# A change to a kernel

A Trainium2 kernel in raw Bass. Each change is traced through the code before it is run; then its result is given, and at the end why.

## The inputs

From the reference program:

~~~python
kernel_name = 'mk_flamingo_gated_d4_seqx_r8_8bc4fb'
~~~

The reference program's inputs, by name, type and shape:

~~~text
x: float32 [16, 128, 256]
ctx_2048: float32 [16, 128, 256]
g_xattn: float32 [4]
g_ffn: float32 [4]
L0_xattn_ssm_kernel: float32 [16, 256]
L0_xattn_D: float32 [16]
L0_ffn_router_w: float32 [64, 256]
L0_ffn_gate_up_proj: float32 [64, 128, 256]
L0_ffn_down_proj: float32 [64, 256, 64]
L0_ffn_shared_gate_w: float32 [64, 256]
L0_ffn_shared_up_w: float32 [64, 256]
L0_ffn_shared_down_w: float32 [256, 64]
L0_ffn_shared_expert_gate_w: float32 [1, 256]
L1_xattn_Wq: float32 [256, 256]
L1_xattn_Wk: float32 [256, 256]
L1_xattn_Wv: float32 [256, 256]
L1_ffn_router_w: float32 [256, 8]
L1_ffn_w1: float32 [8, 256, 1024]
L1_ffn_w2: float32 [8, 512, 256]
L1_ffn_w_gate: float32 [256, 1024]
L1_ffn_w_up: float32 [256, 1024]
L1_ffn_w_down: float32 [1024, 256]
L2_xattn_Wq: float32 [256, 256]
L2_xattn_bq: float32 [256]
L2_xattn_Wkv: float32 [256, 512]
L2_xattn_bkv: float32 [512]
L2_xattn_Wp: float32 [256, 256]
L2_xattn_bp: float32 [256]
L2_ffn_W1: float32 [1024, 256]
L2_ffn_b1: float32 [1024]
L2_ffn_W2: float32 [256, 1024]
L2_ffn_b2: float32 [256]
L2_ffn_s_act1: float32 [1]
L2_ffn_s_act2: float32 [1]
L3_ffn_w1: float32 [1024, 256]
L3_ffn_w2: float32 [256, 1024]
~~~

## The kernel

This version passes the check below. Parts that the changes do not touch are left out, as marked.

~~~python
from contextlib import ExitStack, contextmanager
import numpy as np
import concourse.bass as bass
from concourse import mybir
STOP = 8
START = 0
F32 = mybir.dt.float32
F16 = mybir.dt.float16
BF16 = mybir.dt.bfloat16
ALU = mybir.AluOpType
ACT = mybir.ActivationFunctionType
AXX = mybir.AxisListType.X
P = 128
# ... lines 14 to 16 left out
T = NB * P
# ... lines 18 to 22 left out
    def sb(n, shape, dt=F32):
        return ctx.enter_context(nc.sbuf_tensor(n, shape, dt))
# ... lines 25 to 92 left out
def long_convolution(nc, sh, sems, ctx_flip, ctxT_flip, ssm_pad, ssm_D):
    NH, HD = 16, 8
    W = D + P
    HG = 2
    NG = NH // HG
    R = 3 * HD
    with ExitStack() as ctx:
        def sb(n, shape, dt=F32):
            return ctx.enter_context(nc.sbuf_tensor("conv_" + n, shape, dt))
# ... lines 102 to 124 left out
        with nc.Block() as block:
            @block.sync
            def _(sp):
# ... lines 128 to 137 left out
                with sp.Fori(0, NB // 2) as pair:
                    for par in range(2):
                        b = pair * 2 + par
                        sp.wait_ge(s_S, b * NG + NG)
# ... lines 142 to 153 left out
            def _(pool):
# ... lines 155 to 160 left out
                with pool.Fori(0, NB // 2) as pair:
                    for par in range(2):
                        b = pair * 2 + par
                        pool.wait_ge(s_Y, b * NG + NG)
# ... lines 165 to 169 left out
            def _(dve):
# ... lines 171 to 185 left out
                with dve.Fori(0, NB // 2) as pair:
                    for par in range(2):
                        b = pair * 2 + par
                        for g in range(NG):
                            k = b * NG + g
                            dve.wait_ge(s_S, k + 2 * NG + 1)
                            dve.wait_ge(s_Y, k + 2 * NG - 1)
                            nc.vector.tensor_tensor(A[:, g % 2, :, :], S[:, g % 2, :, 0:W],
                                                    toep[:, g * HG:(g + 1) * HG, :], ALU.mult).then_inc(s_A, 1)
                        dve.wait_ge(s_Y, b * NG + 3 * NG)
# ... lines 196 to 198 left out
            def _(pe):
                pe.sem_inc(s_S, 2 * NG)
                pe.sem_inc(s_Y, 2 * NG)
                def scores(b, par, g):
                    k = b * NG + g
                    pe.wait_ge(s_A, k + 1)
                    for i in range(HG):
                        h = g * HG + i
                        nc.tensor.matmul(S[:, g % 2, i, 0:D], kst[:, par, h, 0:P], qst[:, par, h, :], start=True, stop=True)
                        last = nc.tensor.matmul(S[:, g % 2, i, D:W], kst[:, par, h, P:D], qst[:, par, h, P:D], start=True, stop=True)
                    last.then_inc(s_S, 1)
                def values(b, par, g):
                    pe.wait_ge(s_A, b * NG + g + 3)
                    for i in range(HG):
                        h = g * HG + i
                        nc.tensor.matmul(Y[:, par, 0:D], vpad[:, par, 0, h, :], A[:, g % 2, i, 0:D], start=h == 0, stop=False)
                        last = nc.tensor.matmul(Y[:, par, P:D], vpad[:, par, 1, h, :], A[:, g % 2, i, D:W], start=False, stop=h == NH - 1)
                    last.then_inc(s_Y, 1)
                with pe.Fori(0, NB // 2) as pair:
                    for par in range(2):
                        b = pair * 2 + par
                        pe.wait_ge(s_stack[par], pair * 96 + 96)
                        scores(b, par, 0)
                        pe.wait_ge(s_vpad, b * 2 + 2)
                        pe.wait_ge(s_res, b + 1)
                        for g in range(NG):
                            if g + 1 < NG:
                                scores(b, par, g + 1)
                            values(b, par, g)
# ... lines 228 to 248 left out
    def transposes(self, slot, par):
        return self.TP[:, slot, par, 0:2 * KT * P].rearrange("p (a k c) -> p a k c", a=2, k=KT)
# ... lines 251 to 329 left out
class ExpertWeights:
    def __init__(self, nc, ctx, sh, m, w, name):
# ... lines 332 to 334 left out
        self.s_hi, self.s_lo = (nc.alloc_semaphore(name=f"{name}_{x}") for x in ("hi", "lo"))
# ... lines 336 to 359 left out
def route(nc, sh, m, hT, load, router, weights_T, name):
    NE = m.experts
    NR = 65 if m is MOE0 else NE
    NL = NE + 8
    first, rest_of = range(0, load.n // 3), range(load.n // 3, load.n)
    with ExitStack() as ctx:
        def sb(n, shape, dt=F32):
            return ctx.enter_context(nc.sbuf_tensor(f"{name}_{n}", shape, dt))
        def sem(n):
            return nc.alloc_semaphore(name=f"{name}_{n}")
        rw = sb("rw", [P, KT, NR])
        rwp = sb("rwp", [P, 2, KT, NR], F16)
# ... lines 372 to 388 left out
        with nc.Block() as block:
# ... lines 390 to 410 left out
            def _(pe):
# ... lines 412 to 414 left out
                with pe.Fori(0, NB) as t:
                    i = 0
                    for a, b in PRODUCTS:
                        for k in range(KT):
                            last = nc.tensor.matmul(LP[:, bass.ds(t, 1), 0:NR], sh.hT[:, a, k, bass.ds(t * P, P)], rwp[:, b, k, :],
# ... lines 420 to 467 left out
def experts(nc, sems, sh, m, weights_T, gate, name):
# ... lines 469 to 472 left out
    with ExitStack() as ctx:
        def sb(n, shape, dt=F32):
            return ctx.enter_context(nc.sbuf_tensor(f"{name}_{n}", shape, dt))
# ... lines 476 to 483 left out
        G = ctx.enter_context(nc.psum_tensor(name + "_G", [P, 2, CT], F32))
        U = ctx.enter_context(nc.psum_tensor(name + "_U", [P, 2, CT], F32))
        O = ctx.enter_context(nc.psum_tensor(name + "_O", [P, CT // P, D], F32))
        s_wb, s_G, s_U, s_sg, s_t1, s_a, s_hi, s_lo, s_O = map(sems2, ("wb", "G", "U", "sg", "t1", "a", "hi", "lo", "O"))
        s_res = nc.alloc_semaphore(name=name + "_res")
# ... lines 489 to 495 left out
        with nc.Block() as block:
# ... lines 497 to 506 left out
            def _(act):
                def step(f, u, n):
# ... lines 509 to 511 left out
                    act.wait_ge(s_O[u], n + 1)
# ... lines 513 to 518 left out
            def _(dve):
# ... lines 520 to 533 left out
                with dve.Fori(0, NC) as c:
                    steps(dve, c, step)
                    u = (NF - 1) % 2
                    dve.wait_ge(s_O[u], (c + 1) * uses[u] + 1)
# ... lines 538 to 541 left out
            def _(pe):
# ... lines 543 to 552 left out
                def down(f, u, n):
# ... lines 554 to 559 left out
                    last.then_inc(s_O[u], 1)
                pe.sem_inc(s_O[0], 1)
                pe.sem_inc(s_O[1], 1)
# ... lines 563 to 581 left out
class LoadSplit:
    def __init__(self, nc, ctx, items, name):
        self.nc, self.items = nc, items
        self.s_load = [nc.alloc_semaphore(name=f"{name}_load{i}") for i in range(len(items))]
        self.s_hi = nc.alloc_semaphore(name=name + "_hi")
# ... lines 587 to 592 left out
            act.wait_ge(s_load, 16)
            self.nc.scalar.activation(dst[:, 0, :], stage[:, :], ACT.Copy).then_inc(self.s_hi, 1)
    def vector(self, dve):
        for i, (stage, (dst, _)) in enumerate(zip(self.stages, self.items)):
            dve.wait_ge(self.s_hi, i + 1)
            self.nc.vector.tensor_tensor(dst[:, 1, :], stage[:, :], dst[:, 0, :], ALU.subtract)
    def tensor(self, pe):
        pass
def rms_attention(nc, sems, sh, ctxT, weights, gate):
    NH, HD = 32, 8
    SLOT = 32
    GH = P // SLOT
    NG = NH // GH
    HE = HD + 1
    with ExitStack() as ctx:
        def sb(n, shape, dt=F32):
            return ctx.enter_context(nc.sbuf_tensor("rms_" + n, shape, dt))
        def sem(n):
            return nc.alloc_semaphore(name="rms_" + n)
        qk = sb("qk", [P, NB, 2, NH, HD])
        vf = sb("vf", [P, NB, NH, HD])
        vx = sb("vx", [P, NB, NH, 2, HE], F16)
        ss = sb("ss", [P, NB, 2 * NH])
        rs = sb("rs", [P, NB, 2 * NH])
        with ExitStack() as inner:
            cT = inner.enter_context(nc.sbuf_tensor("rms_cT", [P, 2, KT * T], F16))
            wq, wk, wv = (inner.enter_context(nc.sbuf_tensor(f"rms_{x}", [P, 2, KT * D], F16)) for x in ("wq", "wk", "wv"))
            with ExitStack() as head:
                norm = Layernorm(nc, head, sh, "rms_ln")
                items = [(cT, ctxT), (wq, weights["q"]), (wk, weights["k"]), (wv, weights["v"])]
                run(nc, Transposed(nc, head, sh, "rms_hT", norm), LoadSplit(nc, head, items, "rms_load"))
            sq = inner.enter_context(nc.sbuf_tensor("rms_sq", [P, 2, 2 * D], F32))
            QK = inner.enter_context(nc.psum_tensor("rms_QK", [P, 2, 2, D], F32))
            V = inner.enter_context(nc.psum_tensor("rms_V", [P, 2, 512], F32))
            s_mm, s_sq, s_ev, s_v, s_qk = map(sem, ("mm", "sq", "red", "v", "qk"))
            with nc.Block() as block:
                @block.tensor
                def _(pe):
                    with pe.Fori(0, NB // 2) as pair:
                        for par in range(2):
                            t = pair * 2 + par
                            pe.wait_ge(s_v, t + 1)
                            pe.wait_ge(s_qk, t + 1)
                            for out, x, w in ((QK[:, par, 0, :], None, wq), (QK[:, par, 1, :], cT, wk), (V[:, par, 0:D], cT, wv)):
                                i = 0
                                for a, b in PRODUCTS:
                                    for k in range(KT):
                                        lhs = sh.hT[:, a, k, bass.ds(t * P, P)] if x is None else x[:, a, bass.ds(t * P + k * T, P)]
                                        last = nc.tensor.matmul(out, lhs, w[:, b, k * D:(k + 1) * D], start=i == 0, stop=i == 5)
                                        i += 1
                            last.then_inc(s_mm, 1)
                @block.scalar
                def _(act):
                    act.sem_inc(s_v, 2)
                    with act.Fori(0, NB // 2) as pair:
                        for par in range(2):
                            t = pair * 2 + par
                            act.wait_ge(s_qk, t + 3)
                            act.wait_ge(s_ev, t + 1)
                            nc.scalar.activation(sq[:, par, :], qk[:, t, :, :, :].rearrange("p s h d -> p (s h d)"), ACT.Square).then_inc(s_sq, 1)
                            act.wait_ge(s_mm, t + 1)
                            nc.scalar.activation(vf[:, t, :, :], V[:, par, 0:D].rearrange("p (h d) -> p h d", d=HD),
                                                 ACT.Copy).then_inc(s_v, 1)
                @block.vector
                def _(dve):
                    dve.sem_inc(s_ev, 2)
                    dve.sem_inc(s_qk, 2)
                    with dve.Fori(0, NB // 2) as pair:
                        for par in range(2):
                            t = pair * 2 + par
                            dve.wait_ge(s_mm, t + 1)
                            copy_indexed(nc, qk[:, t, :, :, :], QK[:, par, :, :]).then_inc(s_qk, 1)
                            dve.wait_ge(s_sq, t + 1)
                            nc.vector.reduce_sum(ss[:, t, :], sq[:, par, :].rearrange("p (g d) -> p g d", d=HD),
                                                 axis=AXX).then_inc(s_ev, 1)
        s_root, s_rs = sem("root"), sem("rs")
        eps6 = sb("eps6", [P, 1])
        s_eps = sem("eps")
        s_n = sem("n")
        qs = sb("qs", [P, 2, NH, SLOT], F16)
# ... lines 673 to 680 stand in the diff
        on = sb("on", [P, 2, NH, HD])
        NR = 4
        TQ = ctx.enter_context(nc.psum_tensor("rms_TQ", [P, NG, P], F16))
        TK = ctx.enter_context(nc.psum_tensor("rms_TK", [P, NG, P], F16))
        S = ctx.enter_context(nc.psum_tensor("rms_S", [P, 2, 2, NG // 2, P], F32))
        O = ctx.enter_context(nc.psum_tensor("rms_O", [P, 2, 512], F32))
        s_hi, s_lo, s_TQ, s_TK, s_qT, s_kT, s_S, s_E, s_El, s_vh, s_vl, s_O, s_osum, s_inv, s_on, s_res = map(sem, (
            "hi", "lo", "TQ", "TK", "qT", "kT", "S", "E", "El", "vh", "vl", "O", "osum", "inv", "on", "res"))
        with nc.Block() as block:
            @block.tensor
# ... lines 691 to 697 stand in the diff
                        pe.wait_ge(read, t + 1)
                        for g in range(NG):
                            last = nc.tensor.transpose(out[:, g, :], st[:, par, g * GH:(g + 1) * GH, :].rearrange("p h s -> p (h s)"), sh.identh[:, :])
                        last.then_inc(done, 1)
                def scores(t, par, r):
                    if r == 0:
                        pe.wait_ge(s_qT, t + 2)
                        pe.wait_ge(s_kT, t + 2)
                    pe.wait_ge(s_E, t * NR + r + 1)
                    for i in range(NG // 2):
                        for jj in range(2):
                            g, j = r // 2 * (NG // 2) + i, r % 2 * 2 + jj
                            last = nc.tensor.matmul(S[:, r % 2, jj, i, :], kT[j * SLOT:(j + 1) * SLOT, par, g, :],
                                                    qT[j * SLOT:(j + 1) * SLOT, par, g, :], start=True, stop=True,
                                                    skip_group_check=True)
                    last.then_inc(s_S, 1)
                def values(t, par, r):
                    if r == 0:
                        pe.wait_ge(s_osum, t + 1)
                    pe.wait_ge(s_El, t * NR + r + 1)
                    for i in range(NG // 2):
# ... lines 719 to 742 stand in the diff
                tile(NB - 2, 0, False)
                tile(NB - 1, 1, True)
            @block.scalar
            def _(act):
                act.sem_inc(s_E, 2)
                act.sem_inc(s_qT, 1)
                nc.scalar.activation(vx[:, :, :, 0, 0:HD], vf[:, :, :, :], ACT.Copy).then_inc(s_vh, 1)
                act.wait_ge(s_eps, 1)
                nc.scalar.activation(rs[:, :, :], ss[:, :, :], ACT.Sqrt, bias=eps6[:, 0:1], scale=1.0 / HD).then_inc(s_root, 1)
                def queries(t, par):
                    act.wait_ge(s_TQ, t + 1)
                    act.wait_ge(s_S, t * NR + NR)
                    nc.scalar.activation(qT[:, par, :, :], TQ[:, :, :], ACT.Copy).then_inc(s_qT, 1)
# ... lines 756 to 772 stand in the diff
                tile(NB - 2, 0, False)
                tile(NB - 1, 1, True)
            @block.vector
            def _(dve):
                dve.sem_inc(s_kT, 1)
                dve.sem_inc(s_osum, 1)
                nc.vector.memset(lift[:, :], float(np.log(1024.0)))
                nc.vector.memset(eps6[:, :], 1e-6).then_inc(s_eps, 1)
                nc.vector.memset(vx[:, :, :, 0, HD:HE], 1.0)
                nc.vector.memset(vx[:, :, :, 1, HD:HE], 0.0)
                dve.wait_ge(s_vh, 1)
                nc.vector.tensor_tensor(vx[:, :, :, 1, 0:HD], vf[:, :, :, :], vx[:, :, :, 0, 0:HD], ALU.subtract).then_inc(s_vl, 1)
                nc.vector.memset(qs[:, :, :, :], 0.0)
                nc.vector.memset(ks[:, :, :, :], 0.0).then_inc(s_n, 1)
                dve.wait_ge(s_root, 1)
                nc.vector.reciprocal(ss[:, :, :], rs[:, :, :]).then_inc(s_rs, 1)
                dve.wait_ge(s_rs, 1)
                def stacks(t, par):
                    x = qk[:, t, :, :, :].rearrange("p s h d -> p (s h) d")
                    nc.vector.tensor_tensor(x, x, ss[:, t, :].unsqueeze(2).to_broadcast([P, 2 * NH, HD]), ALU.mult).then_inc(s_n, 1)
                    dve.wait_ge(s_n, t + 2)
                    dve.wait_ge(s_TK, t + 1)
                    for side, st, second in ((0, qs, 1), (1, ks, 2)):
                        for slot in (0, second):
                            last = copy_indexed(nc, st[:, par, :, slot * HD:(slot + 1) * HD], qk[:, t, side, :, :])
                    last.then_inc(s_hi, 1)
                    dve.wait_ge(s_hi, t + 1)
                    nc.vector.tensor_tensor(qs[:, par, :, 2 * HD:3 * HD], qk[:, t, 0, :, :], qs[:, par, :, 0:HD], ALU.subtract)
# ... lines 801 to 807 stand in the diff
                                            osum[:, :, :].rearrange("p (b h) d -> p b h d", b=2), ALU.add).then_inc(s_osum, 1)
                    dve.wait_ge(s_osum, t + 2)
                    nc.vector.reciprocal(inv[:, par, :], osum[:, :, HD]).then_inc(s_inv, 1)
                    dve.wait_ge(s_inv, t + 1)
                    nc.vector.tensor_tensor(on[:, par, :, :], osum[:, :, 0:HD], inv[:, par, :].unsqueeze(2).to_broadcast([P, NH, HD]),
                                            ALU.mult).then_inc(s_on, 1)
                    dve.wait_ge(s_on, 2 * t + 2)
                    nc.vector.scalar_tensor_tensor(out=sh.X[:, t, :], in0=on[:, par, :, :].rearrange("p h d -> p (h d)"),
                                                   scalar=gate, in1=sh.X[:, t, :], op0=ALU.mult, op1=ALU.add).then_inc(s_res, 1)
                def keys(t, par):
                    dve.wait_ge(s_TK, t + 3)
                    dve.wait_ge(s_S, t * NR + NR)
# ... lines 820 to 840 stand in the diff
                tile(NB - 2, 0, False)
                tile(NB - 1, 1, True)
MAGIC = 1.5 * 2.0 ** 23
def transpose_tiles(nc, sems, name, groups, source, target, ident):
    s_T, s_even, s_odd = (nc.alloc_semaphore(name=f"{name}_{n}") for n in ("T", "even", "odd"))
    with ExitStack() as ctx:
        TP = ctx.enter_context(nc.psum_tensor(name + "_TP", [P, 2, 4, P], F32))
        with nc.Block() as block:
            @block.scalar
            def _(act):
                act.sem_inc(s_even, 1)
                with act.Fori(0, NB // 2) as pair:
                    act.wait_ge(s_T, pair * 2 + 1)
                    nc.scalar.activation(target(pair * 2), TP[:, 0, 0:groups, :], ACT.Copy).then_inc(s_even, 1)
            @block.vector
            def _(dve):
                dve.sem_inc(s_odd, 1)
                with dve.Fori(0, NB // 2) as pair:
                    dve.wait_ge(s_T, pair * 2 + 2)
                    copy_indexed(nc, target(pair * 2 + 1), TP[:, 1, 0:groups, :]).then_inc(s_odd, 1)
            @block.tensor
            def _(pe):
                with pe.Fori(0, NB // 2) as pair:
                    for par in range(2):
                        pe.wait_ge((s_even, s_odd)[par], pair + 1)
                        for g in range(groups):
                            last = nc.tensor.matmul(TP[:, par, g, :], source(g, pair * 2 + par), ident, start=True, stop=True)
                        last.then_inc(s_T, 1)
def project(nc, sems, name, parts, weights, evacuate):
    s_mm, s_ev = (nc.alloc_semaphore(name=f"{name}_{n}") for n in ("mm", "ev"))
    with ExitStack() as ctx:
        Q = ctx.enter_context(nc.psum_tensor(name + "_Q", [P, 2, 512], F32))
        with nc.Block() as block:
            @block.tensor
            def _(pe):
                with pe.Fori(0, NB // 2) as pair:
                    for par in range(2):
                        t = pair * 2 + par
                        pe.wait_ge(s_ev, t + 1)
                        i = 0
                        for a, b in PRODUCTS:
                            for k in range(KT):
                                last = nc.tensor.matmul(Q[:, par, 0:D], parts(a, k, t), weights[:, b, k * D:(k + 1) * D],
                                                        start=i == 0, stop=i == 5)
                                i += 1
                        last.then_inc(s_mm, 1)
            @block.vector
            def _(dve):
                dve.sem_inc(s_ev, 2)
                with dve.Fori(0, NB // 2) as pair:
                    for par in range(2):
                        t = pair * 2 + par
                        dve.wait_ge(s_mm, t + 1)
                        evacuate(dve, t, Q[:, par, 0:D]).then_inc(s_ev, 1)
def quantised_attention(nc, sems, sh, a, gate):
    NH, HD = 16, 16
    SLOT = 2 * HD
    GH = P // SLOT
    NG = NH // GH
    HALF = T // 2
    KB = HALF // P
    LN255 = float(np.log(255.0))
    with ExitStack() as ctx:
        def sb(n, shape, dt=F32, where=ctx):
            return where.enter_context(nc.sbuf_tensor("qa_" + n, shape, dt))
        def sem(n):
            return nc.alloc_semaphore(name="qa_" + n)
        qT = sb("qT", [P, NG, T], F16)
        kT = sb("kT", [P, NG, T], F16)
        V = sb("V", [P, NB, D], BF16)
        neg_sq = sb("neg_sq", [P, NB, NH])
        sq = sb("sq", [P, NB, NH])
        svb = sb("svb", [P, D])
        bias = sb("bias", [P, 3, D])
        bv = sb("bv", [P, KT])
        wp = sb("wp", [P, 2, KT * D], F16)
        with ExitStack() as inner:
            cT = sb("cT", [P, 2, KT * T], F16, inner)
            wq, wk, wv = (sb(x, [P, 2, KT * D], F16, inner) for x in ("wq", "wk", "wv"))
            with ExitStack() as head:
# ... lines 921 to 942 left out
            def quantise(side):
# ... lines 944 to 973 left out
                transpose_tiles(nc, sems, "qaT" + side, NG,
# ... lines 975 to 1039 left out
        qb = sb("qb", [P, 2, NG // 2, P], F16)
# ... lines 1041 to 1050 left out
        with ExitStack() as pctx:
# ... lines 1052 to 1054 left out
            O = pctx.enter_context(nc.psum_tensor("qa_O", [P, NH * HD], F32))
# ... lines 1056 to 1065 left out
            with nc.Block() as block:
# ... lines 1067 to 1073 left out
                def _(pe):
                    pe.sem_inc(s_Sb, NH)
                    def scores(h, out, first):
                        g, j = h // GH, h % GH
                        rows = slice(j * SLOT, (j + 1) * SLOT)
                        for c in range(0, HALF, 512):
                            last = nc.tensor.matmul(out[:, c:c + 512], qb[rows, g // 2, g % 2, :],
                                                    kT[rows, g, first + c:first + c + 512], start=True, stop=True)
                        return last
                    def transposes(h, half):
                        for b in range(KB):
                            last = nc.tensor.transpose(TP[:, b, :], pb[:, h % 4, half, b, :], sh.ident16[:, :])
                        return last
                    def step(i, tile):
                        if (t := tile(1)) is not None:
                            h = (i - 1) % NH
                            pe.wait_ge(s_Eb, t * NH + h + 1)
                            scores(h, Sb, HALF).then_inc(s_Sb, 1)
# ... lines 1092 to 1096 left out
                        if (t := tile(0)) is not None:
# ... lines 1098 to 1101 left out
                            scores(h, Sa[:, h % 2, :], 0).then_inc(s_Sa, 1)
# ... lines 1103 to 1120 left out
                def _(act):
                    act.sem_inc(s_Ea, 2)
                    act.sem_inc(s_Eb, 1)
                    def exponential(t, h, half, scores):
                        return nc.scalar.activation(e16[:, h % 2, half, :], scores, ACT.Exp, bias=nb[:, h % 2:h % 2 + 1],
# ... lines 1126 to 1206 left out
def quantised_ffn(nc, sems, sh, a, gate):
# ... lines 1208 to 1210 left out
    with ExitStack() as ctx:
        def sb(n, shape, dt=F32, where=ctx):
            return where.enter_context(nc.sbuf_tensor("qf_" + n, shape, dt))
# ... lines 1214 to 1288 left out
        O = ctx.enter_context(nc.psum_tensor("qf_O", [P, 2, 2, D], F32))
        s_H, s_r, s_z, s_hq, s_O, s_res = map(sem, ("H", "r", "z", "hq", "O", "res"))
        with nc.Block() as block:
            @block.tensor
            def _(pe):
# ... lines 1294 to 1300 left out
                pe.sem_inc(s_O, 4)
                with pe.Fori(0, T // CT // 2) as pair:
                    for par in range(2):
# ... lines 1304 to 1307 left out
                        for bank in range(2):
# ... lines 1309 to 1314 left out
                            last.then_inc(s_O, 1)
# ... lines 1316 to 1327 left out
            def _(dve):
                dve.sem_inc(s_z, 2)
                dve.sem_inc(s_res, 2)
                def outputs(ch):
                    for bank in range(2):
                        dve.wait_ge(s_O, 2 * ch + bank + 5)
# ... lines 1334 to 1336 left out
                with dve.Fori(0, T // CT // 2) as pair:
                    for par in range(2):
                        ch = pair * 2 + par
                        dve.wait_ge(s_O, 2 * ch + 2)
# ... lines 1341 to 1347 left out
def causal_attention(nc, sems, sh, a, gate):
    NH, HD = 16, 16
    SLOT = 64
    NG = NH // 2
    HE = HD + 1
    SCALE = float(HD) ** -0.5
    LIFT = float(np.log(4096.0))
    with ExitStack() as ctx:
        def sb(n, shape, dt=F32):
            return ctx.enter_context(nc.sbuf_tensor("ca_" + n, shape, dt))
# ... lines 1358 to 1360 left out
        vx = sb("vx", [P, 2, NB, NH, HE], F16)
# ... lines 1362 to 1366 left out
        qT = sb("qT", [P, 2, NG, P], F16)
        kT = sb("kT", [P, 2, NG, P], F16)
# ... lines 1369 to 1371 left out
        E = sb("E", [P, 2, 8, P])
# ... lines 1373 to 1376 left out
        TQ = ctx.enter_context(nc.psum_tensor("ca_TQ", [P, NG, P], F16))
        ET = ctx.enter_context(nc.psum_tensor("ca_ET", [P, 8, P], F32))
        O = ctx.enter_context(nc.psum_tensor("ca_O", [P, 512], F32))
        s_load, s_set, s_set1, s_mask, s_vx, s_qlo, s_klo, s_hi, s_khi, s_T, s_tr, s_S, s_m, s_d, s_E, s_ET, s_eh, s_el, s_V, s_inv, s_on, s_res = map(sem, (
            "load", "set", "set1", "mask", "vx", "qlo", "klo", "hi", "khi", "T", "tr", "S", "m", "d", "E", "ET", "eh", "el", "V", "inv", "on", "res"))
# ... lines 1382 to 1388 left out
        with nc.Block() as block:
# ... lines 1390 to 1413 left out
            def _(pe):
# ... lines 1415 to 1420 left out
                def scores(t, par, r):
                    n = t * 2 + r
                    pe.wait_ge(s_d, n + 1)
                    for j in range(2):
                        nc.tensor.matmul(S[:, r, j, :, :], sh.ident16[:, :], mask[:, :, :], start=True, stop=False, skip_group_check=True)
                    for i in range(4):
                        for j in range(2):
                            rows = slice(j * SLOT, (j + 1) * SLOT)
                            last = nc.tensor.matmul(S[:, r, j, i, :], qT[rows, par, r * 4 + i, :], kT[rows, par, r * 4 + i, :],
                                                    start=False, stop=True, skip_group_check=True)
                    last.then_inc(s_S, 1)
                def transposes(t, par, side):
                    stack, ready = ((qs, s_qlo), (ks, s_klo))[side]
                    pe.wait_ge(ready, t + 1)
                    pe.wait_ge(s_tr, 2 * t + side + 1)
                    for g in range(NG):
                        last = nc.tensor.transpose(TQ[:, g, :], stack[:, par, 2 * g:2 * g + 2, :].rearrange("p h s -> p (h s)"), sh.identh[:, :])
                    last.then_inc(s_T, 1)
                def exponentials(t, r):
                    n = t * 2 + r
                    pe.wait_ge(s_E, n + 3)
                    pe.wait_ge(s_el, n + 1)
                    for i in range(8):
                        last = nc.tensor.transpose(ET[:, i, :], E[:, r, i, :], sh.ident[:, :])
                    last.then_inc(s_ET, 1)
                def values(t, r):
                    pe.wait_ge(s_el, t * 2 + r + 2)
                    if r == 0:
                        pe.wait_ge(s_res, t + 1)
                    for i in range(8):
                        h = (r * 4 + i % 4) * 2 + i // 4
                        for n, (e, v) in enumerate(PRODUCTS):
                            last = nc.tensor.matmul(O[:, h * HE:(h + 1) * HE], eT[:, r, e, i, :], vx[:, v, t, h, :],
                                                    start=n == 0, stop=n == 2, skip_group_check=True)
                    last.then_inc(s_V, 1)
                def tile(t, par, ahead):
                    exponentials(t, 0)
                    if ahead >= 1:
                        pe.wait_ge(s_tr, 2 * t + 5)
                        scores(t + 1, 1 - par, 0)
                        scores(t + 1, 1 - par, 1)
                    exponentials(t, 1)
                    values(t, 0)
                    if ahead == 2:
                        transposes(t + 2, par, 0)
                    values(t, 1)
# ... lines 1467 to 1471 left out
                for r in range(2):
                    scores(0, 0, r)
# ... lines 1474 to 1477 left out
            def _(act):
# ... lines 1479 to 1482 left out
                nc.scalar.activation(vx[:, 0, :, :, 0:HD].rearrange("p t h d -> p (t h) d"),
# ... lines 1484 to 1492 left out
                def exponentials(t):
                    for r in range(2):
                        n = t * 2 + r
                        act.wait_ge(s_d, n + 3)
                        act.wait_ge(s_ET, n + 1)
                        nc.scalar.activation(E[:, r, :, :], d[:, r, :, :, :].rearrange("p a b c -> p (a b) c"), ACT.Exp,
                                             bias=lift[:, 0:1], scale=SCALE).then_inc(s_E, 1)
                def tile(t, par, ahead):
# ... lines 1501 to 1505 left out
                    if ahead >= 1:
                        exponentials(t + 1)
# ... lines 1508 to 1510 left out
                exponentials(0)
# ... lines 1512 to 1514 left out
            def _(dve):
# ... lines 1516 to 1521 left out
                nc.vector.memset(vx[:, 0, :, :, HD:HE], 1.0)
                nc.vector.memset(vx[:, 1, :, :, HD:HE], 0.0).then_inc(s_set1, 1)
                dve.wait_ge(s_vx, 1)
                nc.vector.tensor_tensor(vx[:, 1, :, :, 0:HD].rearrange("p t h d -> p (t h) d"),
                                        cx[:, :, :].rearrange("p t (h d) -> p (t h) d", d=HD),
                                        vx[:, 0, :, :, 0:HD].rearrange("p t h d -> p (t h) d"), ALU.subtract).then_inc(s_set1, 1)
# ... lines 1528 to 1536 left out
                def output(t):
                    o = O[:, 0:NH * HE].rearrange("p (h d) -> p h d", d=HE)
# ... lines 1539 to 1568 left out
def ternary_ffn(nc, sems, sh, a, gate):
    F = 1024
    NF = F // P
    with ExitStack() as ctx:
        def sb(n, shape, dt=F32, where=ctx):
            return where.enter_context(nc.sbuf_tensor("tf_" + n, shape, dt))
# ... lines 1575 to 1653 left out
        O = ctx.enter_context(nc.psum_tensor("tf_O", [P, 2, 512], F32))
        s_H, s_h, s_g, s_c, s_gi, s_T, s_gT, s_O, s_tmp, s_res = map(sem, ("H", "h", "g", "chain2", "gi", "T", "gT", "O", "tmp", "res"))
        with nc.Block() as block:
            @block.tensor
            def _(pe):
                pe.sem_inc(s_T, 2)
                pe.sem_inc(s_O, 2)
# ... lines 1661 to 1667 left out
                def down(t, par):
# ... lines 1669 to 1677 left out
                    last.then_inc(s_O, 1)
# ... lines 1679 to 1684 left out
            def _(act):
                act.sem_inc(s_gT, 2)
                with act.Fori(0, NB // 2) as pair:
# ... lines 1688 to 1692 left out
                    for par in range(2):
                        t = pair * 2 + par
                        act.wait_ge(s_T, t + 3)
                        act.wait_ge(s_O, t + 1)
                        nc.scalar.activation(gT[:, par, :, :], TP[:, par, :, :], ACT.Copy).then_inc(s_gT, 1)
            @block.vector
            def _(dve):
# ... lines 1700 to 1702 left out
                with dve.Fori(0, NB // 2) as pair:
# ... lines 1704 to 1724 left out
                    for par in range(2):
                        t = pair * 2 + par
                        dve.wait_ge(s_O, t + 3)
# ... lines 1728 to 1740 left out
    before = nc.snapshot_sems()
# ... lines 1742 to 1843 left out
~~~

## The check

Each version is built for the chip and then run in the instruction-level simulator with its race detector on. The run must end, and the outputs must be finite and agree with the reference within bounds. A version can fail by a data race, a semaphore race, a deadlock, NaN or inf, wrong values, a read of memory that it has not written, or a refusal by the build. The simulator fills memory that was never written with NaN and refuses most reads of bytes that still belong to an earlier tile. The race detector takes semaphore waits and drains, with what follows from them, as order. Queue order serves between TensorE's matmuls and transposes, except in the row-tile case below; on another engine it does not order a compute instruction's write after an earlier compute instruction's read, whatever the distance. It also counts as data races, when nothing orders them, two engines on one PSUM bank and 32-partition quadrant, reads included; two matmuls from different row tiles of one tiling mode into one bank and quadrant; and two Pool instructions in which different Q7 cores both read or both write the same 16 partitions, the cores being counted from each operand's start partition. A wait on an engine's compute instruction covers its earlier compute instructions. Most reads of SBUF or PSUM bytes last written under another tensor's name are refused, padding included.

## Change 1, to the kernel above

~~~diff
--- before.py
+++ after.py
@@ -673,8 +673,8 @@
         ks = sb("ks", [P, 2, NH, SLOT], F16)
         qT = sb("qT", [P, 2, NG, P], F16)
         kT = sb("kT", [P, 2, NG, P], F16)
-        E = sb("E", [P, 2, 2, NG // 2, P])
-        Ep = sb("Ep", [P, 2, 2, 2, NG // 2, P], F16)
+        E = sb("E", [P, 4, 2, NG // 2, P])
+        Ep = sb("Ep", [P, 4, 2, 2, NG // 2, P], F16)
         lift = sb("lift", [P, 1])
         osum = sb("osum", [P, NH, HE])
         inv = sb("inv", [P, 2, NH])
@@ -691,7 +691,7 @@
             def _(pe):
                 pe.sem_inc(s_TK, 2)
                 pe.sem_inc(s_S, 2 * NR)
-                pe.sem_inc(s_O, 2)
+                pe.sem_inc(s_O, NR)
                 def transposes(t, par):
                     pe.wait_ge(s_lo, t + 1)
                     for side, st, out, read, done in ((0, qs, TQ, s_qT, s_TQ), (1, ks, TK, s_kT, s_TK)):
@@ -719,24 +719,24 @@
                         for jj in range(2):
                             h = (r // 2 * (NG // 2) + i) * GH + r % 2 * 2 + jj
                             out = O[:, h // 16, h % 16 * 2 * HE:(h % 16 + 1) * 2 * HE]
-                            nc.tensor.matmul(out, Ep[:, r % 2, 0, jj, i, :], vx[:, t, h, :, :].rearrange("p a d -> p (a d)"),
+                            nc.tensor.matmul(out, Ep[:, r, 0, jj, i, :], vx[:, t, h, :, :].rearrange("p a d -> p (a d)"),
                                              start=True, stop=False, skip_group_check=True)
-                            last = nc.tensor.matmul(out[:, 0:HE], Ep[:, r % 2, 1, jj, i, :], vx[:, t, h, 0, :],
+                            last = nc.tensor.matmul(out[:, 0:HE], Ep[:, r, 1, jj, i, :], vx[:, t, h, 0, :],
                                                     start=False, stop=True, skip_group_check=True)
                     last.then_inc(s_O, 1)
                 def tile(t, par, last):
-                    for r in range(1, NR):
-                        scores(t, par, r)
-                        values(t, par, r - 1) if r < NR - 1 else None
-                    if not last:
-                        transposes(t + 1, 1 - par)
-                    values(t, par, NR - 2)
-                    if not last:
-                        scores(t + 1, 1 - par, 0)
-                    values(t, par, NR - 1)
+                    for r in range(NR):
+                        if r + 2 < NR:
+                            scores(t, par, r + 2)
+                        elif not last:
+                            scores(t + 1, 1 - par, r + 2 - NR)
+                        if r == 1 and not last:
+                            transposes(t + 1, 1 - par)
+                        values(t, par, r)
                 pe.wait_ge(s_vl, 1)
                 transposes(0, 0)
                 scores(0, 0, 0)
+                scores(0, 0, 1)
                 with pe.Fori(0, NB // 2 - 1) as pair:
                     for par in range(2):
                         tile(pair * 2 + par, par, False)
@@ -756,17 +756,19 @@
                 def exponentials(t, r):
                     act.wait_ge(s_S, t * NR + r + 1 + 2 * NR)
                     act.wait_ge(s_O, t * NR + r + 1)
-                    for out in (E[:, r % 2, :, :, :], Ep[:, r % 2, 0, :, :, :]):
+                    for out in (E[:, r, :, :, :], Ep[:, r, 0, :, :, :]):
                         last = nc.scalar.activation(out, S[:, r % 2, :, :, :], ACT.Exp, bias=lift[:, 0:1], scale=float(HD) ** -0.5)
                     last.then_inc(s_E, 1)
                 def tile(t, par, last):
-                    for r in range(1, NR):
+                    for r in range(2, NR):
                         exponentials(t, r)
                     if not last:
                         queries(t + 1, 1 - par)
                         exponentials(t + 1, 0)
+                        exponentials(t + 1, 1)
                 queries(0, 0)
                 exponentials(0, 0)
+                exponentials(0, 1)
                 with act.Fori(0, NB // 2 - 1) as pair:
                     for par in range(2):
                         tile(pair * 2 + par, par, False)
@@ -801,7 +803,7 @@
                     nc.vector.tensor_tensor(ks[:, par, :, HD:2 * HD], qk[:, t, 1, :, :], ks[:, par, :, 0:HD], ALU.subtract).then_inc(s_lo, 1)
                 def output(t, par):
                     o = O[:, :, 0:16 * 2 * HE].rearrange("p b (h x) -> p b h x", x=2 * HE)
-                    dve.wait_ge(s_O, t * NR + NR + 2)
+                    dve.wait_ge(s_O, t * NR + 2 * NR)
                     nc.vector.tensor_copy(osum[:, :, :].rearrange("p (b h) d -> p b h d", b=2), o[:, :, :, 0:HE]).then_inc(s_on, 1)
                     dve.wait_ge(s_on, 2 * t + 1)
                     nc.vector.tensor_tensor(osum[:, :, :].rearrange("p (b h) d -> p b h d", b=2), o[:, :, :, HE:2 * HE],
@@ -820,21 +822,20 @@
                     nc.vector.tensor_copy(kT[:, par, :, :], TK[:, :, :]).then_inc(s_kT, 1)
                 def low(t, r):
                     dve.wait_ge(s_E, t * NR + r + 3)
-                    nc.vector.tensor_tensor(Ep[:, r % 2, 1, :, :, :], E[:, r % 2, :, :, :], Ep[:, r % 2, 0, :, :, :],
+                    nc.vector.tensor_tensor(Ep[:, r, 1, :, :, :], E[:, r, :, :, :], Ep[:, r, 0, :, :, :],
                                             ALU.subtract).then_inc(s_El, 1)
                 def tile(t, par, last):
+                    if not last:
+                        stacks(t + 1, 1 - par)
+                    low(t, 0)
                     low(t, 1)
                     if not last:
-                        stacks(t + 1, 1 - par)
+                        keys(t + 1, 1 - par)
                     low(t, 2)
                     low(t, 3)
-                    if not last:
-                        keys(t + 1, 1 - par)
-                        low(t + 1, 0)
                     output(t, par)
                 stacks(0, 0)
                 keys(0, 0)
-                low(0, 0)
                 with dve.Fori(0, NB // 2 - 1) as pair:
                     for par in range(2):
                         tile(pair * 2 + par, par, False)
~~~

### Trace

1. The hunks, in order.
   - E goes from 2 to 4 slots, and so does Ep (SBUF).
   - The preset of `s_O` goes from 2 to NR=4.
   - `values` reads `Ep[:, r, ...]`. PE `tile` is reordered so scores run two rounds ahead, and `scores(0, 0, 1)` is added before the loop.
   - ACT `exponentials` writes slot r. ACT `tile` runs rounds 2, 3, then queries and rounds 0, 1 of the next tile, with `exponentials(0, 1)` in the prologue.
   - `output` waits on `s_O` for `t * NR + 2 * NR` instead of `t * NR + NR + 2`.
   - DVE `low` uses slot r. DVE `tile` is reordered and the prologue `low(0, 0)` is dropped.

2. Space. E was 2·2·4·128·4 = 8 KiB and becomes 16 KiB. Ep was 8 KiB and becomes 16 KiB, so growth is 16 KiB per partition. The PSUM shapes of the quantised block (Sa, Sb, TP and O in 16 KiB) suggest T=2048 and NB=16. The printed rms tensors that live at this point are qk 32, vf 16, vx 18, ss 4, rs 4, qs/ks/qT/kT 16, E/Ep 32, on 2, osum and inv about 1.4 KiB: about 126 KiB. hT and X add about 32 KiB. The Trainium skill's SBUF page gives about 208 KiB usable. The remaining shared tensors are left out, so the total cannot be completed, but the visible margin is large.

3. Which exponential does each round's scores need? Write n = 4t+r. `pe.wait_ge(s_E, t * NR + r + 1)` with preset 2 asks for n-1 exponentials, so exponential n-2 has finished. S slot r%2 was last read by n-2. Round n=1, now in the prologue, waits for 2, which the preset meets, and writes slot 1, untouched. n=2 waits for 3: exponential 0 is done. n=4 (tile 1, round 0) waits for 5: exponential 2 is done. The S slots are safe.

4. May ACT overwrite Ep too early? `act.wait_ge(s_O, t * NR + r + 1)` with preset 4 asks for n-3 values, so values n-4 is done. Slot r was last used by n-4. n=0..3 pass on the preset with empty slots; n=4 needs 5, so values 0 is done; n=63 needs 64, so values 59 is done. E slot r is read by low n-4, and values n-4 waited `s_El` for n-3, so that read is also ordered. With the old preset of 2 the distance was two and there were two slots; both changed together.

5. DVE `low` n waits `s_E` for n+3, so exponential n is complete (the E activation precedes the Ep one that increments). Its write to `Ep[:, r, 1]` must follow values n-4: exponential n waited for that. `s_El` is incremented only by `low`, four times per tile in order 0,1,2,3, from tile 0 now that the prologue call is gone. Values n waits for n+1, matching low n. No count is missing or doubled.

6. `output(t)`: preset 4 plus 4(t+1) values gives 4t+8, exactly `t * NR + 2 * NR`. t=0 waits for 8, t=15 for 68, the final total. O is rewritten by values(t+1,0), which waits `s_osum` for t+2: preset 1 plus outputs 0..t, incremented after the second O read. The removed early ordering of values does not expose O.

7. qT and kT. Could scores running further ahead meet an overwrite? `queries(t)` waits `s_S` for 4t+4; preset 8 makes that 4t-4 scores, through (t-2, 3), the last reader of the same parity. `keys(t)` waits the same. scores(t,0) waits `s_qT` and `s_kT` for t+2, each with preset 1, hence queries(t) and keys(t). Both parities are passed right: `scores(t + 1, 1 - par, r + 2 - NR)` gives rounds 0 and 1.

8. TQ and TK. transposes(t+1) waits `s_lo` for t+2, and `s_qT`, `s_kT` for t+2, so tile t has been evacuated. `stacks(t+1)` waits `s_TK` for t+2, i.e. transposes(t-1) done with preset 2. Those transposes had waited for the DVE subtracts of stacks(t-1), so the DVE rewrite of qs and ks is also ordered after DVE's own earlier reads.

9. Deadlock, tile 0. PE: S(0,2), V(0,0), S(0,3), T(1), V(0,1), S(1,0), V(0,2), S(1,1), V(0,3). DVE: stacks(1), low 0, low 1, keys(1), low 2, low 3, output(0). ACT: exp 2, exp 3, queries(1), exp 4, exp 5.
   - S(0,2) needs exp 0, and V(0,0) needs low 0, reached after stacks(1), which waits only on `s_TK` ≥ 2 (preset) and its own increments.
   - keys(1) needs T(1), which needs stacks(1), queries(0), keys(0): all earlier. T(1) follows V(0,0) and S(0,3), the latter needing exp 1.
   - V(0,1) needs low 1, before keys(1). S(1,0) needs exp 2, queries(1) and keys(1). queries(1) follows exp 3, which needs S(0,3): issued already.
   - V(0,2) needs low 2 after keys(1), free. S(1,1) needs exp 3. V(0,3) needs low 3. output(0) then runs.
   - exp 4 needs V(0,0) and S(1,0); exp 5 needs V(0,1) and S(1,1). No cycle appears.

10. A middle tile adds two edges: V(t,0) needs output(t-1), before stacks(t+1) on DVE, and exp(t,2) needs V(t-1,2), earlier on PE. Last tile 15: PE issues S(2), V0, S(3), V1, V2, V3; ACT does exp 2, 3; DVE does low 0..3 and output. Scores and exponentials total 64 each, and `s_S` reaches 72 against exp 63's wait of 72.

11. PSUM. S has four banks, bank (r%2, jj) always taking row tile j = r%2·2+jj, so two row tiles never share a bank. Values in O still run start then continue for each head back to back; interleaved scores and transposes go to other banks, so the Trainium skill's PSUM rule about a second `first_mm` clearing an open group's bits is not touched.

12. DVE's own hazards after reordering. osum is rewritten by output(t) after `s_on` ≥ 2t covered its last reader; inv likewise. on[par] is read by the residual op of t-2, covered by the wait on the later `s_on` of output(t-1). New slots of E and Ep are filled whole before any read, so no stale bytes appear. `s_O` has only PE increments, and every wait is monotone.

13. The riskiest new access is exponential n writing `Ep[:, r, 0]` while values may still read that slot; `act.wait_ge(s_O, t * NR + r + 1)` against `pe.sem_inc(s_O, NR)` closes it. The remaining doubt is unseen SBUF allocation. A pass is the forecast.

Verdict before the run: it passes the check (chance of passing: 92 in 100).

### Result

The version passed the check.

## Why change 1 passed

A near version read memory that it had not written, or went out of bounds:

~~~text
RuntimeError: Attempt to read data for psum tensor rms_O (id: 14) accessed memory that's potentially conflicting with
  - moe0_route_LP (line 385, 
~~~

From that version to this one:

~~~diff
--- before.py
+++ after.py
@@ -804,5 +804,5 @@
                 def output(t, par):
                     o = O[:, :, 0:16 * 2 * HE].rearrange("p b (h x) -> p b h x", x=2 * HE)
-                    dve.wait_ge(s_O, t * NR + NR + 2)
+                    dve.wait_ge(s_O, t * NR + 2 * NR)
                     nc.vector.tensor_copy(osum[:, :, :].rearrange("p (b h) d -> p b h d", b=2), o[:, :, :, 0:HE]).then_inc(s_on, 1)
                     dve.wait_ge(s_on, 2 * t + 1)
~~~

The easiest place to break is the read of `O` in `output`. The preset of `s_O` rose from 2 to 4 through `pe.sem_inc(s_O, NR)`, and each tile adds four increments. Tile t is therefore complete at 4 + 4(t+1) = 4t+8, which is exactly `dve.wait_ge(s_O, t * NR + 2 * NR)`.

The near version kept `t * NR + NR + 2`. At t=0 that is 6, met by the preset and two rounds of `values`. By `h // 16`, rounds 0 and 1 fill heads 0 to 15 in the first bank of `O`, and rounds 2 and 3 fill heads 16 to 31 in the second. `nc.vector.tensor_copy(osum...)` reads both banks, so the second could still hold bytes of an earlier tensor. The message names psum tensor `rms_O` against `moe0_route_LP`, and the wait is the only line that differs. The rule is the check's: most reads of bytes last written under another tensor's name are refused, as this one was.

The same preset serves ACT. `act.wait_ge(s_O, t * NR + r + 1)` now means that values n-4 has finished, which matches four slots of `E` and `Ep`. `values(t+1, 0)` still waits `s_osum` for t+2, so `O` is not rewritten before `output(t)` has read it.

On a chip. No chip run of this version is shown, and a pass in the simulator leaves that open.

The trace in hindsight. Step 6 decided it: 4t+8 for the wait, 8 at t=0 and 68 at t=15, both correct on recount. Step 4 closed the slot reuse, and steps 9 and 10 the order of the queues.

Step 10 is false in "A middle tile adds two edges". `queries(t+1)` and `keys(t+1)` wait `s_S` for 4t+8, which with preset 8 needs 4t scores. That is the preset alone at t=0 but scores (t-1, 3) from t=1. `stacks(t+1)` likewise needs transposes(t-1), and exp(t,3) needs V(t-1,3). These point to earlier PE work and form no cycle.

Step 2 guessed NB=16 and rested on left-out tensors; the pass settles that the allocation fits. Step 13 named the `Ep` overwrite as riskiest, while the near run shows the `output` wait failing; step 6 had closed it.

To carry over. When a semaphore's preset is raised to allow more buffer slots, recompute every wait on that semaphore, above all a consumer's wait for a whole tile: preset plus all of the tile's increments.
